# A change to a kernel

A Trainium2 kernel in Tile for eight cores. Each change is traced through the code before it is run; then its result is given, and at the end why.

## The inputs

From the reference program:

~~~python
kernel_name = 'mk_seq_preln_d1_jaxref_r4_1d669d'
~~~

The reference program's inputs, by name, type and shape, before any split over the cores:

~~~text
L0_attn_x: bfloat16 [8, 1024, 256]
L0_attn_ln_g: bfloat16 [256]
L0_attn_ln_b: bfloat16 [256]
L0_attn_W_in: bfloat16 [256, 1024]
L0_attn_conv_w: bfloat16 [512, 1, 4]
L0_attn_conv_b: bfloat16 [512]
L0_attn_W_xproj: bfloat16 [512, 96]
L0_attn_W_dt: bfloat16 [64, 512]
L0_attn_b_dt: bfloat16 [512]
L0_attn_A_log: bfloat16 [512, 16]
L0_attn_D_param: bfloat16 [512]
L0_attn_W_out: bfloat16 [512, 256]
L0_ffn_Wg: bfloat16 [256, 8]
L0_ffn_bg: bfloat16 [8]
L0_ffn_W1: bfloat16 [8, 256, 512]
L0_ffn_b1: bfloat16 [8, 512]
L0_ffn_W2: bfloat16 [8, 512, 256]
L0_ffn_b2: bfloat16 [8, 256]
L0_ffn_gamma: bfloat16 [256]
L0_ffn_beta: bfloat16 [256]
~~~

## The kernel

This version passes the check below. Parts that the changes do not touch are left out, as marked.

~~~python
import contextlib
from concourse import mybir
from concourse.masks import make_identity
F = mybir.ActivationFunctionType
A = mybir.AluOpType
BF = mybir.dt.bfloat16
F32 = mybir.dt.float32
ET = mybir.EngineType
TCS = [256, 256, 256, 128, 128]
NCH = len(TCS)
OFF = [sum(TCS[:i]) for i in range(NCH)]
NTS = [t // 128 for t in TCS]
# ... lines 13 to 19 stand in the diff
EPS = 1e-5
def input_shard_spec():
    return {"L0_attn_x": (("core_a", "core_b", "hbm"), None, None)}
def kernel(tc, ins, outs):
    nc = tc.nc
    V, S, P, T = nc.vector, nc.scalar, nc.gpsimd, nc.tensor
    out = outs[0]
    p = {k.replace("L0_", ""): v for k, v in ins.items()}
    x = p["attn_x"]
    events = []
    def at(t, f, *a):
        events.append((t, len(events), f, a))
    with contextlib.ExitStack() as es:
        cst = es.enter_context(tc.sbuf_pool(name="cst", bufs=1))
        sb = es.enter_context(tc.sbuf_pool(name="sb", bufs=2))
        ps = es.enter_context(tc.psum_pool(name="ps", bufs=1))
        def mm():
            return ps.tile([128, 512], F32, name="mm", tag="m", bufs=6)
# ... lines 38 to 42 left out
        cwr = sb.tile([1, 2048], BF, name="cwr", tag="dg", bufs=4)
# ... lines 44 to 50 left out
        for nm, ap, eng in (("g", p["attn_ln_g"], nc.sync), ("b", p["attn_ln_b"], nc.sync), ("cb", p["attn_conv_b"], nc.scalar), ("bdt", p["attn_b_dt"], nc.sync), ("D", p["attn_D_param"], nc.sync)):
            k = ap.shape[0] // 128
            eng.dma_start(out=rows[r0:r0 + k, :], in_=ap[:].rearrange("(k q) -> k q", q=128))
# ... lines 54 to 63 left out
        I = cst.tile([128, 128], BF, name="I")
# ... lines 65 to 71 left out
        cws = sb.tile([128, 4, 512], BF, name="cws", tag="Cb", bufs=4)
# ... lines 73 to 87 left out
        st = [dict() for _ in range(NCH)]
# ... lines 89 to 91 left out
        def consts0():
# ... lines 93 to 96 left out
            make_identity(nc, I[:])
        at(-5.0, consts0)
        def warm(n):
            pt = ps.tile([128, 512], F32, name="acc", tag="acc", bufs=1)
            for i in range(n):
                T.matmul(pt[:], lhsT=nk[:, 0:128], rhs=nk[:], start=True, stop=True)
        def vecs():
            pr = mm()
            T.matmul(pr[:, 0:16], lhsT=rows[:, :], rhs=I[:16, :16], start=True, stop=True)
            V.tensor_copy(vec[:], pr[:, 0:16])
        def cwp(k):
            pt = mm()
            T.matmul(pt[:], lhsT=ones[:], rhs=cwr[:].rearrange("o (c k) -> o k c", k=4)[:, k, :], start=True, stop=True)
            S.activation(cws[:, k, :], pt[:], F.Copy)
# ... lines 111 to 113 left out
        def late_loads(after):
            def ld(name, shape, src):
                t = cst.tile(shape, BF, name=name)
                i = nc.sync.dma_start(out=t[:], in_=src)
# ... lines 118 to 125 left out
            ld("bg", [1, 8], p["ffn_bg"][:].rearrange("(a d) -> a d", a=1))
            ld("W1", [128, 8, 2, 512], p["ffn_W1"][:, :, :].rearrange("e (k q) f -> q e k f", q=128))
            ld("W2", [128, 8, 4, 256], p["ffn_W2"][:, :, :].rearrange("e (k q) f -> q e k f", q=128))
        def lateconst():
            V.tensor_copy(I2[:], I[:].rearrange("q (t o) -> q t o", o=1).broadcast_to([128, 128, 2]))
            P.tensor_scalar(sel[:], I[0:32, 0:32], 1.0 / 256, None, A.mult)
            P.tensor_copy(sel1[:], I[0:8, 0:8].rearrange("q (e o) -> q e o", o=1).broadcast_to([8, 8, 128]))
            for k in range(4):
                P.tensor_scalar(dD[:, k, :], I[:], col("D", k), None, A.mult)
        def w1fold(lo, hi):
            if lo == 0:
                cell["fold"] = mm()
                T.matmul(cell["fold"][:, 0:32], lhsT=W["b1"][:, :], rhs=sel[:], start=True, stop=False, skip_group_check=True)
            for j in range(4 * lo, 4 * hi):
                for kt in range(2):
                    T.matmul(cell["fold"][:, j:j + 1], lhsT=W["W1"][:, j // 4, kt, j % 4 * 128:(j % 4 + 1) * 128], rhs=nk[:, 0:1], start=False, stop=j == 31 and kt == 1, skip_group_check=True)
# ... lines 142 to 149 stand in the diff
            S.activation(vt[:], cell["fold2"][:32, 0:128], F.Copy)
            cell["vd"] = nc.dram_tensor("vdram", [32, 128], BF)
            nc.sync.dma_start(out=cell["vd"][:, :], in_=vt[:])
        def w1fold4(e):
            nc.gpsimd.dma_start(out=W["W1"][:, e, :, :], in_=cell["vd"][4 * e:4 * e + 4, :].rearrange("(p o a) f -> p o (a f)", p=1, o=1).broadcast_to([128, 2, 512]), accum_op=A.add)
        def pstat(lo, hi):
            for b in range(lo, hi):
                V.bn_stats(bs[:, b, :], xt[:, b, :])
# ... lines 158 to 166 stand in the diff
            for b in range(lo, hi):
                i = V.tensor_scalar(h[:, b, :], xt[:, b, :], q[:, 0, b:b + 1], qk[:, 0, b:b + 1], A.mult, A.add)
            return i
        def pxr(lo, hi):
            V.tensor_scalar(qk[:, 1, lo:hi], q[:, 1, lo:hi], 1.0, None, A.add)
            V.scalar_tensor_tensor(qk[:, 2, lo:hi], mv[:, lo:hi, 0], -1.0, q[:, 1, lo:hi], A.mult, A.mult)
            for b in range(lo, hi):
                V.tensor_scalar(xr[:, b, :], xt[:, b, :], qk[:, 1, b:b + 1], qk[:, 2, b:b + 1], A.mult, A.add)
        def phT(c, cell):
            pt = mm()
            for k in range(2):
                for b in range(2):
                    T.matmul(pt[:, k * 256 + b * 128:k * 256 + (b + 1) * 128], lhsT=h[:, 2 * c + b, k * 128:(k + 1) * 128], rhs=I[:], start=True, stop=True)
            cell["hT", c] = pt
        def phT2(c, cell):
            for k in range(2):
                V.tensor_scalar(hT[:, k, 4 + c * 256:260 + c * 256], cell["hT", c][:, k * 256:(k + 1) * 256], col("g", k), col("b", k), A.mult, A.add)
        def pu(c, kp, cell):
            pt = mm()
            t0 = c * 256
            for kk in range(2):
                k = 2 * kp + kk
                i = 0
                for tap in range(4):
                    for kt in range(2):
                        T.matmul(pt[:, kk * 256:(kk + 1) * 256], lhsT=Wc[tap][:, kt, k * 128:(k + 1) * 128], rhs=hT[:, kt, 1 + tap + t0:257 + tap + t0], start=i == 0, stop=i == 7)
                        i += 1
            cell["u", c, kp] = pt
        def pu2(c, kp, cell, func):
            for kk in range(2):
                k = 2 * kp + kk
                S.activation(u[:, k, c * 256:(c + 1) * 256], cell["u", c, kp][:, kk * 256:(kk + 1) * 256], func, bias=col("cb", k))
        def pz(c, kp, cell):
            pt = mm()
            for kk in range(2):
                k = 2 * kp + kk
                for kt in range(2):
                    T.matmul(pt[:, kk * 256:(kk + 1) * 256], lhsT=Win[:, kt, 512 + k * 128:512 + (k + 1) * 128], rhs=hT[:, kt, 4 + c * 256:260 + c * 256], start=kt == 0, stop=kt == 1)
            cell["z", c, kp] = pt
        def pz2(c, kp, cell, func):
            S.activation(z[:, 2 * kp:2 * kp + 2, c * 256:(c + 1) * 256], cell["z", c, kp][:].rearrange("q (k t) -> q k t", k=2), func)
        def pdbc(c, cell):
            ts = slice(c * 256, (c + 1) * 256)
# ... lines 210 to 216 stand in the diff
            cell["dbc", c], cell["pB", c] = pt, pb
        def pdbc2(c, cell):
            ts = slice(c * 256, (c + 1) * 256)
            dbc = sb.tile([96, 256], BF, name="dbc")
            V.tensor_copy(dbc[:], cell["dbc", c][:96, :256])
            V.tensor_copy(Bt[:, 2 * c:2 * c + 2, :], cell["pB", c][:, :32].rearrange("q (b n) -> q b n", n=16))
            cell["dbcs", c] = dbc
            nc.sync.dma_start(out=cdram[:, ts], in_=dbc[80:96, :])
        def pdt(c, kp, cell):
            pt = mm()
            for kk in range(2):
                k = 2 * kp + kk
                T.matmul(pt[:, kk * 256:(kk + 1) * 256], lhsT=Wdt[:, k * 128:(k + 1) * 128], rhs=cell["dbcs", c][0:64, :], start=True, stop=True)
            cell["dt", c, kp] = pt
        def pdt2(c, kp, cell, func):
            for kk in range(2):
                k = 2 * kp + kk
                S.activation(dl[:, k, c * 256:(c + 1) * 256], cell["dt", c, kp][:, kk * 256:(kk + 1) * 256], func, bias=col("bdt", k))
        def aneg():
            S.activation(Aneg[:], Alog[:], F.Exp)
        def aneg2():
            V.tensor_scalar(Aneg[:], Aneg[:], -1.0, None, A.mult)
        def q0(c):
            d = st[c]
            o, n = OFF[c], TCS[c]
            d["du"] = sb.tile([128, 4, 256], BF, name="du", bufs=1)
            d["duT"] = sb.tile([128, 2, 512], BF, name="duT")
            V.tensor_tensor(d["du"][:, :, :n], dl[:, :, o:o + n], u[:, :, o:o + n], A.mult)
        def qT(c, b):
            d = st[c]
            pt = mm()
            for k in range(4):
                T.matmul(pt[:, k * 128:(k + 1) * 128], lhsT=d["du"][:, k, b * 128:(b + 1) * 128], rhs=I[:], start=True, stop=True)
            d["pT", b] = pt
        def qT2(c, b):
            if c == 0 and b == 0:
                V.tensor_copy(st[c]["duT"][:, b, :], st[c]["pT", b][:])
            else:
                S.activation(st[c]["duT"][:, b, :], st[c]["pT", b][:], F.Copy)
        def qg(c, b, lo=0, hi=8):
            if lo == 0:
                st[c].setdefault("dg", {})[b] = sb.tile([128, 8, 128, 2], BF, name="dg", tag="dg", bufs=4)
            V.tensor_tensor(
                st[c]["dg"][b][:, lo:hi], I2[:].rearrange("q t (o l) -> q o t l", o=1).broadcast_to([128, hi - lo, 128, 2]),
                Bt[:, OFF[c] // 128 + b, 2 * lo:2 * hi].rearrange("q (h o l) -> q h o l", o=1, l=2).broadcast_to([128, hi - lo, 128, 2]), A.mult)
        def qa0(c):
            a0 = sb.tile([128, 4, NST], F32, name="a0")
            V.tensor_tensor(a0[:], Aneg[:], dl[:, :, OFF[c]:OFF[c] + 1].broadcast_to([128, 4, NST]), A.mult)
            st[c]["a0"] = a0
        def qa1(c):
            S.activation(st[c]["a0"][:], st[c]["a0"][:], F.Exp)
        def qC(c):
            n = TCS[c]
            w = 2048 // n
            st[c]["Cb"] = []
            for j in range(16 // w):
                t = sb.tile([128, 2048], BF, name="Cb", tag="Cb", bufs=4)
                nc.sync.dma_start(out=t[:].rearrange("q (n t) -> q n t", t=n), in_=cdram[w * j:w * j + w, OFF[c]:OFF[c] + n].rearrange("(a n) t -> a n t", a=1).broadcast_to([128, w, n]))
                st[c]["Cb"].append(t)
        NR = 12
        def un(c, i):
            return i // UPK[c], SPU[c] * (i % UPK[c])
        def sbegin(c):
            d = st[c]
            d["carry"] = sb.tile([128, 4, NST], BF, name="carry")
            d["yz"] = sb.tile([128, 4, 256], BF, name="yz")
            if c == 0:
                pairs = [cst.tile([128, 1024], BF, name=f"rg{i}") for i in range(NR // 2)]
                W["ring"] = [pairs[i // 2][:, i % 2 * 512:i % 2 * 512 + 512] for i in range(NR)]
                for t in pairs:
                    V.memset(t[:].rearrange("q (n t) -> q n t", n=4)[:, :, 0:1], 0.0)
                fl = [xt[:].rearrange("q b d -> q (b d)")[:, i * 1024:(i + 1) * 1024] for i in range(2)]
                fl += [w[:].rearrange("q k c -> q (k c)") for w in Wc] + [Win[:, i, :] for i in range(2)] + [hT[:, i, 0:1024] for i in range(2)]
                W["a34"] = fl + [t[:] for t in pairs]
        def sexp(c, i):
            k, n0 = un(c, i)
            n = TCS[c]
            if c == 3:
                a = W["a34"][i]
                for j in range(4):
                    S.activation(a.rearrange("q (h s t) -> q h s t", h=2, t=128)[:, :, j, 1:], dl[:, k, OFF[c]:OFF[c] + 256].rearrange("q (h t) -> q h t", t=128)[:, :, 1:], F.Exp, scale=Aneg[:, k, n0 + j:n0 + j + 1])
                S.activation(a.rearrange("q (s t) -> q s t", t=128)[:, :, 0:1], zz[:].rearrange("q (n o) -> q n o", o=1), F.Copy)
                return
            a = W["ring"][(GU[c] + i) % NR].rearrange("q (n t) -> q n t", t=n)
            for j in range(SPU[c]):
                S.activation(a[:, j, 1:], dl[:, k, OFF[c] + 1:OFF[c] + n], F.Exp, scale=Aneg[:, k, n0 + j:n0 + j + 1])
        def scorr(c, k):
            st[c]["corr", k] = sb.tile([128, NST], BF, name="corr")
            P.tensor_tensor(st[c]["corr", k][:], st[c]["a0"][:, k, :], st[c - 1]["carry"][:, k, :], A.mult)
        def sm(c, i):
# ... lines 307 to 310 left out
            for j in range(SPU[c]):
                for b in range(NTS[c]):
                    n = n0 + j
                    ops.append((j * TCS[c] + b * 128, 128, d["duT"][:, b, k * 128:(k + 1) * 128], d["dg"][b][:, n // 2, :, n % 2]))
                if c > 0:
                    ops.append((j * TCS[c], 1, I[:], d["corr", k][:, n0 + j:n0 + j + 1]))
            for jj, (o, wd, lt, rh) in enumerate(ops):
                T.matmul(m[:, o:o + wd], lhsT=lt, rhs=rh, start=jj == 0, stop=jj == len(ops) - 1, skip_group_check=True)
            d["m", i] = m
        def sscan(c, i):
# ... lines 321 to 323 left out
            if c < 3:
                V.tensor_tensor_scan(d["s", i // 4][:, i % 4, :], W["ring"][(GU[c] + i) % NR], d["m", i][:], 0.0, A.mult, A.add)
            else:
                V.tensor_tensor_scan(d["s", i // 4][:, i % 4, :], W["a34"][i][:, (c - 3) * 512:(c - 2) * 512], d["m", i][:], 0.0, A.mult, A.add)
        def sr(c, i):
            d = st[c]
            k, n0 = un(c, i)
            n = TCS[c]
            r = sb.tile([128, 512], BF, name="r", bufs=6)
            eng = V if (i % 8 == 5 and c == 0) or (c == NCH - 1 and i in (11, 13, 15)) else P
            o = n0 * n % 2048
            eng.tensor_tensor(r[:], d["s", i // 4][:, i % 4, :], d["Cb"][n0 * n // 2048][:, o:o + 512], A.mult)
            d["r", i] = r
            if i % 4 == 3 and c + 1 < NCH:
                lo = SPU[c] * (i // 4 * 4 % UPK[c])
                P.tensor_copy(d["carry"][:, k, lo:lo + 4 * SPU[c]], d["s", i // 4][:].rearrange("q a (n t) -> q (a n) t", t=n)[:, :, n - 1])
        def sy(c, i):
            d = st[c]
            k, n0 = un(c, i)
            n, g = TCS[c], SPU[c]
            if i % 16 == 0:
                d["y"] = ps.tile([128, 512], F32, name="y", tag="y", bufs=1)
                for e in range(g):
                    T.matmul(d["y"][:, e * n:(e + 1) * n], lhsT=dD[:, k + e, :], rhs=u[:, k + e, OFF[c]:OFF[c] + n], start=e == 0, stop=False, skip_group_check=True)
            for j in range(g):
                T.matmul(d["y"][:, (k % g) * n:(k % g + 1) * n], lhsT=I[:], rhs=d["r", i][:, j * n:(j + 1) * n], start=False, stop=i % 16 == 15 and j == g - 1, skip_group_check=True)
        def syz(c, kp):
            d = st[c]
            n, g = TCS[c], SPU[c]
            V.tensor_tensor(d["yz"][:, g * kp:g * kp + g, :n], d["y"][:].rearrange("q (k t) -> q k t", k=g), z[:, g * kp:g * kp + g, OFF[c]:OFF[c] + n], A.mult)
        def ln_stats(c, src):
            d = st[c]
            NT, n = NTS[c], TCS[c]
            b_ = sb.tile([128, 2, 6], F32, name="bst2")
            m_ = sb.tile([128, 2, 2], F32, name="mv2")
            d["lq"] = sb.tile([128, 2, 2], F32, name="lq")
            d["lm"] = m_
            for b in range(NT):
                V.bn_stats(b_[:, b, :], src(b))
# ... lines 363 to 368 stand in the diff
            NT, n = NTS[c], TCS[c]
            V.scalar_tensor_tensor(d["lq"][:, 1, :NT], d["lm"][:, :NT, 0], -1.0, d["lq"][:, 0, :NT], A.mult, A.mult)
        def m1(c):
            d = st[c]
            NT, n = NTS[c], TCS[c]
            pt = mm()
            for b in range(NT):
                o = pt[:, b * 256:(b + 1) * 256]
                for k in range(4):
                    T.matmul(o, lhsT=d["yz"][:, k, b * 128:(b + 1) * 128], rhs=W["Wout"][:, k, :], start=k == 0, stop=False)
                T.matmul(o, lhsT=I[:], rhs=xr[:, OFF[c] // 128 + b, :], start=False, stop=True)
            d["p1"] = pt
        def m1b(c):
            d = st[c]
            NT, n = NTS[c], TCS[c]
            d["x2"] = sb.tile([128, 2, 256], F32, name="x2", bufs=1)
            S.activation(d["x2"][:].rearrange("q b d -> q (b d)")[:, :NT * 256], d["p1"][:, :NT * 256], F.Copy)
        def m2(c):
            d = st[c]
            NT, n = NTS[c], TCS[c]
            d["xf"] = sb.tile([128, 2, 256], BF, name="xf")
            d["x2b"] = sb.tile([128, 2, 256], BF, name="x2b")
            for b in range(NT):
                if c < NCH - 1:
# ... lines 393 to 398 stand in the diff
            NT, n = NTS[c], TCS[c]
            pt = mm()
            for k in range(2):
                for b in range(NT):
                    T.matmul(pt[:, k * n + b * 128:k * n + (b + 1) * 128], lhsT=d["xf"][:, b, k * 128:(k + 1) * 128], rhs=I[:], start=True, stop=True)
            d["p3"] = pt
        def m3b(c):
            d = st[c]
            NT, n = NTS[c], TCS[c]
            d["xfT"] = sb.tile([128, 2, 256], BF, name="xfT")[:, :, :n]
            d["xfp"] = sb.tile([128, 2, 256], BF, name="xfp")[:, :, :n]
            if c < NCH - 1:
                S.activation(d["xfT"], d["p3"][:, :2 * n].rearrange("q (k t) -> q k t", k=2), F.Copy)
            else:
                V.tensor_copy(d["xfT"], d["p3"][:, :2 * n].rearrange("q (k t) -> q k t", k=2))
            S.activation(d["xfp"], d["p3"][:, :2 * n].rearrange("q (k t) -> q k t", k=2), F.Copy, bias=1.0)
        def m4(c):
            d = st[c]
            NT, n = NTS[c], TCS[c]
            pt = mm()
            for b in range(NT):
                for k in range(2):
                    T.matmul(pt[:, b * 8:b * 8 + 8], lhsT=d["xfT"][:, k, b * 128:(b + 1) * 128], rhs=W["Wg"][:, k, :], start=k == 0, stop=False)
                T.matmul(pt[:, b * 8:b * 8 + 8], lhsT=ones[:], rhs=W["bg"][:], start=False, stop=True)
            d["p4"] = pt
        def m4b(c):
            d = st[c]
            NT, n = NTS[c], TCS[c]
            nt = NT
# ... lines 428 to 435 left out
        def m4e(c):
            d = st[c]
            S.activation(d["ex"], d["ex"], F.Exp)
        def m4c(c):
            d = st[c]
            NT, n = NTS[c], TCS[c]
            nt = NT
            w = sb.tile([128, 2, 8], F32, name="w")[:, :nt]
            sm_ = sb.tile([128, 2, 1], F32, name="sm")[:, :nt]
# ... lines 445 to 450 left out
        def m5(c):
            d = st[c]
            NT, n = NTS[c], TCS[c]
            pw = mm()
            for b in range(NT):
                T.matmul(pw[:8, b * 128:(b + 1) * 128], lhsT=d["wb"][:, b, :], rhs=I[:], start=True, stop=True)
            d["pw"] = pw
        def m5b(c):
            d = st[c]
            NT, n = NTS[c], TCS[c]
            d["wT"] = sb.tile([8, 256], BF, name="wT")[:, :n]
            V.tensor_copy(d["wT"], d["pw"][:8, :n])
            if not QUICK[c]:
                dr = nc.dram_tensor(f"wdram{c}", [8, n], BF)
                nc.sync.dma_start(out=dr[:, :], in_=d["wT"])
                d["wB"] = sb.tile([128, 8, 256], BF, name="wB", bufs=1)[:, :, :n]
                nc.sync.dma_start(out=d["wB"], in_=dr[:, :].rearrange("(o e) t -> o e t", o=1).broadcast_to([128, 8, n]))
        def m6(c):
            d = st[c]
            NT, n = NTS[c], TCS[c]
            tag = "acc" if c < NCH - 1 else "y"
            d["acc"] = ps.tile([128, 512], F32, name=tag, tag=tag, bufs=1)
            for b in range(NT):
                o = d["acc"][:, b * 256:(b + 1) * 256]
                T.matmul(o, lhsT=d["wT"][:, b * 128:(b + 1) * 128], rhs=W["b2"][:], start=b == 0, stop=False, skip_group_check=True)
                T.matmul(o, lhsT=I[:], rhs=d["xf"][:, b, :], start=False, stop=False, skip_group_check=True)
        def wsel(c, e):
            n, g = TCS[c], SPU[c]
            pt = mm()
            for j in range(g):
                T.matmul(pt[:, j * n:(j + 1) * n], lhsT=sel1[:, e + j, :], rhs=st[c]["wT"], start=True, stop=True)
                st[c]["ws", e + j] = pt[:, j * n:(j + 1) * n]
            st[c]["wp", e] = pt
        def wselb(c, e):
            n, g = TCS[c], SPU[c]
            if e == 0:
                st[c]["wB"] = sb.tile([128, 8, 256], BF, name="wB", bufs=1)[:, :, :n]
            S.activation(st[c]["wB"][:, e:e + g, :], st[c]["wp", e][:].rearrange("q (j t) -> q j t", t=n), F.Copy)
        def mxe(c, e):
            d = st[c]
            n = TCS[c]
            xe = sb.tile([128, 2, 256], BF, name="xe", bufs=3)
            src = d["ws", e] if c == NCH - 1 else d["wB"][:, e, :]
            V.tensor_tensor(xe[:, :, :n], d["xfp"], src.rearrange("q (a t) -> q a t", a=1).broadcast_to([128, 2, n]), A.mult)
            d["xe", e] = xe
        def mw1(c, e, fp):
            d = st[c]
            n, g = TCS[c], SPU[c]
            pt = mm() if c < NCH - 1 or e % 2 else ps.tile([128, 512], F32, name="m", tag="m", bufs=6)
            for ff in range(g):
                fi = g * fp + ff
                for kt in range(2):
                    T.matmul(pt[:, ff * n:(ff + 1) * n], lhsT=W["W1"][:, e, kt, fi * 128:(fi + 1) * 128], rhs=d["xe", e][:, kt, :n], start=kt == 0, stop=kt == 1)
            d["ph", e, fp] = pt
        def mrelu(c, e, fp):
            d = st[c]
            hh = sb.tile([128, 512], BF, name="hh", bufs=4)
            if (c == NCH - 1 and e % 2):
                V.tensor_scalar(hh[:], d["ph", e, fp][:], 0.0, None, A.max)
            else:
                S.activation(hh[:], d["ph", e, fp][:], F.Relu)
            d["hh", e, fp] = hh
        def mw2(c, e, fp):
            d = st[c]
            n, g = TCS[c], SPU[c]
            last = e == 7 and fp == 4 // g - 1
            for b in range(NTS[c]):
                for ff in range(g):
                    T.matmul(d["acc"][:, b * 256:(b + 1) * 256], lhsT=d["hh", e, fp][:, ff * n + b * 128:ff * n + (b + 1) * 128], rhs=W["W2"][:, e, g * fp + ff, :], start=False, stop=last and b == NTS[c] - 1 and ff == g - 1, skip_group_check=True)
        def m9(c):
            d = st[c]
            NT, n = NTS[c], TCS[c]
            o = sb.tile([128, 2, 256], BF, name="o")
            d["o"] = o
            for b in range(NT):
                if c < NCH - 1:
                    S.activation(o[:, b, :], d["acc"][:, b * 256:(b + 1) * 256], F.Identity, scale=d["lq"][:, 0, b:b + 1], bias=d["lq"][:, 1, b:b + 1])
                else:
                    V.tensor_scalar(o[:, b, :], d["acc"][:, b * 256:(b + 1) * 256], d["lq"][:, 0, b:b + 1], d["lq"][:, 1, b:b + 1], A.mult, A.add)
        def m10(c):
            d = st[c]
            NT, n = NTS[c], TCS[c]
            o = d["o"]
            E = P if c < NCH - 1 else V
            E.tensor_tensor(o[:, :NT], o[:, :NT], W["gam"][:].rearrange("q (o d) -> q o d", o=1).broadcast_to([128, NT, 256]), A.mult)
            E.tensor_tensor(o[:, :NT], o[:, :NT], d["x2b"][:, :NT], A.add)
        def gather(c):
            d = st[c]
            NT, n = NTS[c], TCS[c]
            ev = sb.tile([128, 4096], BF, name="ev", bufs=1)[:, :8 * NT * 256].rearrange("q (r f) -> q r f", r=8)
            with tc.collective(replica_groups=[list(range(8))], shared_outs=[ev], sems=1) as cc:
                (recv,) = cc.sems
                cc.remote_dma_broadcast_einops(ev, d["o"][:].rearrange("q b d -> q (b d)")[:, :NT * 256], remote_sem=recv, repeat="R p f -> S p R f")
                cc.wait_inc(recv, 16, acquire=[ev])
            for b in range(NT):
                for hf in range(2 if c == NCH - 1 else 1):
                    w = 8 if c < NCH - 1 else 4
                    (nc.scalar if hf else nc.sync).dma_start(
                        out=out[hf * w:hf * w + w, OFF[c] + b * 128:OFF[c] + (b + 1) * 128, :].rearrange("r q d -> q r d"), in_=ev[:, hf * w:hf * w + w, b * 256:(b + 1) * 256])
        cell = {}
        at(-4.9, warm, 8)
        for k in range(4):
            at(-4.8 + .01 * k, cwp, k)
        at(-4.7, aneg)
# ... lines 555 to 560 stand in the diff
        at(-4.25, warm, 7)
        at(-3.84, aneg2)
        for i in range(8):
            at(-4.2 + 0.01 * i + (.2 if i > 3 else 0), wcmul, i)
        at(-4.1, phT2, 0, cell)
        at(-3.85, lateconst)
        for kp in range(2):
            at(-3.8 + .2 * kp, pu, 0, kp, cell)
            at(-3.7 + .2 * kp, pu2, 0, kp, cell, F.Silu)
        at(-3.2, pdbc, 0, cell)
        at(-3.15, pdbc2, 0, cell)
        for kp in range(2):
            at(-3.1 + .1 * kp, pdt, 0, kp, cell)
            at(-3.05 + .1 * kp, pdt2, 0, kp, cell, F.Softplus)
        at(-2.9, qC, 0)
# ... lines 576 to 694 stand in the diff
~~~

## The check

Each version is built for the chip and then run in the instruction-level simulator with its race detector on. The run must end, and the outputs must be finite and agree with the reference within bounds. A version can fail by a data race, a semaphore race, a deadlock, NaN or inf, wrong values, a read of memory that it has not written, or a refusal by the build. The simulator fills memory that was never written with NaN and refuses most reads of bytes that still belong to an earlier tile. Tile gives a tile its slot at its first write; tiles of one tag take their slots in the order in which the code first writes them, while other ready work may be reordered; a deadlock over slots is found when the kernel is built. The race detector takes semaphore waits and drains, with what follows from them, as order. Queue order serves between TensorE's matmuls and transposes, except in the row-tile case below; on another engine it does not order a compute instruction's write after an earlier compute instruction's read, whatever the distance. It also counts as data races, when nothing orders them, two engines on one PSUM bank and 32-partition quadrant, reads included; two matmuls from different row tiles of one tiling mode into one bank and quadrant; and two Pool instructions in which different Q7 cores both read or both write the same 16 partitions, the cores being counted from each operand's start partition. A wait on an engine's compute instruction covers its earlier compute instructions. Most reads of SBUF or PSUM bytes last written under another tensor's name are refused, padding included.

## Change 1, to the kernel above

~~~diff
--- before.py
+++ after.py
@@ -13,7 +13,7 @@
 SPU = [512 // t for t in TCS]
 UPK = [16 // k for k in SPU]
 NUS = [4 * k for k in UPK]
-QUICK = [False, True, True, True, True]
+QUICK = [True] * 5
 GU = [sum(NUS[:i]) for i in range(NCH + 1)]
 NST = 16
 SEQ = 1024
@@ -142,8 +142,10 @@
         def w1fold2():
             v = cst.tile([128, 32], BF, name="fv")
             S.activation(v[:], cell["fold"][:, 0:32], F.Copy)
-            pt = mm()
-            T.matmul(pt[:32, 0:128], lhsT=v[:], rhs=I[:], start=True, stop=True)
+            cell["fv"] = v
+        def w1fold2b():
+            pt = mm()
+            T.matmul(pt[:32, 0:128], lhsT=cell["fv"][:], rhs=I[:], start=True, stop=True)
             cell["fold2"] = pt
         def w1fold3():
             vt = cst.tile([32, 128], BF, name="fvt")
@@ -158,9 +160,11 @@
             for b in range(lo, hi):
                 V.bn_aggr(mv[:, b, :], bs[:, b, :])
             V.tensor_scalar(q[:, 0, lo:hi], mv[:, lo:hi, 1], 1.0 + EPS, EPS * EPS, A.mult, A.add)
+        def ppow(lo, hi):
             P.tensor_tensor(q[:, 0, lo:hi], q[:, 0, lo:hi], mhalf[:, :hi - lo], A.pow)
         def pq1(lo, hi):
             V.tensor_scalar(q[:, 1, lo:hi], mv[:, lo:hi, 1], EPS, None, A.add)
+        def pq1p(lo, hi):
             P.tensor_tensor(q[:, 1, lo:hi], q[:, 1, lo:hi], mhalf[:, :hi - lo], A.pow)
         def ph(lo, hi):
             V.scalar_tensor_tensor(qk[:, 0, lo:hi], mv[:, lo:hi, 0], -1.0, q[:, 0, lo:hi], A.mult, A.mult)
@@ -210,7 +214,7 @@
             pt = mm()
             for k in range(4):
                 T.matmul(pt[:96, :256], lhsT=Wxp[:, k, :], rhs=u[:, k, ts], start=k == 0, stop=k == 3)
-            pb = mm()
+            pb = pt[:, 256:288]
             for b in range(2):
                 for k in range(4):
                     T.matmul(pb[:, b * 16:(b + 1) * 16], lhsT=u[:, k, c * 256 + b * 128:c * 256 + (b + 1) * 128], rhs=Wxp[:, k, 64:80], start=k == 0, stop=k == 3)
@@ -363,6 +367,9 @@
             for b in range(NT):
                 V.bn_aggr(m_[:, b, :], b_[:, b, :])
             V.tensor_scalar(d["lq"][:, 0, :NT], m_[:, :NT, 1], EPS, None, A.add)
+        def ln_pow(c):
+            d = st[c]
+            NT, n = NTS[c], TCS[c]
             P.tensor_tensor(d["lq"][:, 0, :NT], d["lq"][:, 0, :NT], mhalf[:, :NT], A.pow)
         def ln_nb(c):
             d = st[c]
@@ -393,6 +400,9 @@
                     S.activation(d["xf"][:, b, :], d["x2"][:, b, :], F.Identity, scale=d["lq"][:, 0, b:b + 1], bias=d["lq"][:, 1, b:b + 1])
                 else:
                     V.tensor_scalar(d["xf"][:, b, :], d["x2"][:, b, :], d["lq"][:, 0, b:b + 1], d["lq"][:, 1, b:b + 1], A.mult, A.add)
+        def m2b(c):
+            d = st[c]
+            NT, n = NTS[c], TCS[c]
             P.tensor_tensor(d["x2b"][:, :NT], d["x2"][:, :NT], W["bet"][:].rearrange("q (o d) -> q o d", o=1).broadcast_to([128, NT, 256]), A.add)
         def m3(c):
             d = st[c]
@@ -555,6 +565,7 @@
         at(-4.6, pstat, 0, 2)
         def phf():
             late_loads(ph(0, 2))
+        at(-4.55, ppow, 0, 2)
         at(-4.5, phf)
         at(-4.4, vecs)
         at(-4.3, phT, 0, cell)
@@ -576,119 +587,223 @@
         at(-2.8, qg, 0, 0, 0, 8)
         at(-2.8, qg, 0, 1, 0, 3)
         at(-2.7, q0, 0)
-        at(0.05, qg, 0, 1, 3, 8)
         for b in range(2):
             at(-2.2 + .02 * b, qT, 0, b)
             at(-2.15 + .02 * b, qT2, 0, b)
         at(-2.1, sbegin, 0)
+        tasks = {}
+        def key(f, a):
+            return (f.__name__,) + tuple(v for v in a if isinstance(v, int))
+        def task(pr, eng, dur, f, *a, deps=(), acq=(), rel=(), lat=0.0, fset=None, lock=None, k=None):
+            k = k or key(f, a)
+            assert k not in tasks, k
+            tasks[k] = dict(pr=pr, eng=eng, dur=dur, f=f, a=a, deps=[d for d in deps if d], acq=acq, rel=rel, lat=lat, fset=fset, lock=lock)
+        free = dict(m=6, mlead=4, s=3, r=6, y=1, acc=1, hh=4, xe=3, wB=1, x2=1, du=0, duT=1, dg=1, corr=2, Cb=1, a0=2)
         U = 1.5
         TT = [U * GU[c] for c in range(NCH + 1)]
-        L = U * 32
+        GRP = [0, 1, 2, 3, 3]
+        def unit(g):
+            c = max(j for j in range(NCH) if GU[j] <= g)
+            return c, g - GU[c]
         for c in range(NCH):
-            T0 = TT[c]
-            if c > 0:
-                at(T0 - 16 * U, sbegin, c)
-                for k in range(4):
-                    at(T0 + U * (UPK[c] * k - 3.2), scorr, c, k)
-            for i in range(NUS[c]):
+            T0, g, n = TT[c], GRP[c], NUS[c]
+            for k in range(4):
+                if c > 0:
+                    last = UPK[c] * (k + 1) - 1
+                    pk = [("sr", c - 1, i) for i in range(UPK[c - 1] * k, UPK[c - 1] * (k + 1)) if i % 4 == 3]
+                    task(T0 + U * (UPK[c] * k - 4), "Pool", .15, scorr, c, k, deps=[("qa1", c)] + pk, acq=["corr"], rel=["a0"] if k == 3 else ())
+            for i in range(n):
                 t = T0 + U * i
-                if c < 4:
-                    at(max(t - U * (NR - 1.6), -2.0) if c < 3 else T0 + U * (1.25 * i - 9), sexp, c, i)
-                at(max(t - U * 2.6, -1.9), sm, c, i)
-                at(t, sscan, c, i)
-                at(t + 0.3, sr, c, i)
-                lag = U * (3.2 if c < NCH - 1 else max(1.8, 3.3 - .15 * i))
-                at(t + lag + (1.7 if i == 16 else 0.21 if i == 17 else 0), sy, c, i)
+                k = i // UPK[c]
+                if c < 3:
+                    gu = GU[c] + i - NR
+                    task(max(t - U * 10, -2.0 + .01 * i), "ACT", .8, sexp, c, i, fset="exp", deps=[("pdt2", g, k // 2) if g else None, ("sscan",) + unit(gu) if gu >= 0 else None])
+                elif c == 3:
+                    dp = [("pxr", 7, 8)] if i < 2 else [("pz", 3, 1), ("pu", 3, 1)] if i < 10 else [("sscan", 2, 21 + 2 * (i - 10)), ("sscan", 2, 20 + 2 * (i - 10))]
+                    task(T0 + U * (1.2 * i - 10), "ACT", 1.7, sexp, c, i, fset="exp", deps=dp + [("pdt2", 3, 0), ("pdt2", 3, 1)])
+                task(t - U * 2.6, "PE", .36, sm, c, i, acq=["m", "mlead"], rel=["corr"] if c and i % UPK[c] == UPK[c] - 1 else (), deps=([("qT2", c, b) for b in range(NTS[c])] if c else []) + [("qg", c, b) + ((3, 8) if c == 0 and b else ()) for b in range(NTS[c]) if c or (b == 1 and i % 8 > 2)] + [("scorr", c, k) if c else None])
+                if i == n - 1:
+                    tasks["sm", c, i]["rel"] = list(tasks["sm", c, i]["rel"]) + ["duT"] + ["dg"]
+                task(t, "DVE", 1.12, sscan, c, i, deps=[("sexp", min(c, 3), i), ("sm", c, i)], acq=["s"] if i % 4 == 0 else (), rel=["m", "mlead"])
+                onv = (i % 8 == 5 and c == 0) or (c == NCH - 1 and i in (11, 13, 15))
+                task(t + 0.3, "DVE" if onv else "Pool", .35 if onv else 1.11 + (.3 if i % 4 == 3 else 0), sr, c, i, deps=[("sscan", c, i), ("qC", c) if c else None] + [("sr", c, j) for j in (i - 1, i - 2, i - 3) if i % 4 == 3], acq=["r"], rel=(["s"] if i % 4 == 3 else []) + (["Cb"] if i == n - 1 else []))
+                task(t + 3, "PE", .3 + (.35 if i % 16 == 0 else 0), sy, c, i, deps=[("sr", c, i), ("sy", c, i - 1) if i else None], acq=["y"] if i % 16 == 0 else (), rel=["r"])
                 if i % 16 == 15:
-                    at(t + lag + (2.4 if i == 15 and c < 3 else 1.4), syz, c, i // 16)
+                    task(t + 3.2, "DVE", .6, syz, c, i // 16, deps=[("sy", c, i), ("pz2", g, 0), ("pz2", g, 1)], rel=["y"])
         def timeP(c, t):
-            at(t, phT, c, cell)
-            at(t + 1.2, phT2, c, cell)
+            task(t, "PE", .35, phT, c, cell, deps=[("ph", 2 * c, 2 * c + 2)], acq=["m"])
+            task(t + 1.2, "DVE", .92, phT2, c, cell, deps=[("phT", c)], rel=["m"])
             for kp in range(2):
-                at(t + 2.6 + 2.4 * kp, pu, c, kp, cell)
-                at(t + 8.0 + .01 * kp, pu2, c, kp, cell, F.Silu)
-                at(t + 7.2 + 1.4 * kp, pz, c, kp, cell)
-                at(t + 8.8 + .2 * kp, pz2, c, kp, cell, F.Silu)
-            at(t + 12.3, pdbc, c, cell)
-            at(t + 14.5, pdbc2, c, cell)
+                task(t + 2.6 + 2.4 * kp, "PE", 2.3, pu, c, kp, cell, deps=[("phT2", c), ("phT2", c - 1) if c > 1 else None], acq=["m"])
+                task(t + 6.0 + .01 * kp, "ACT", .72, pu2, c, kp, cell, F.Silu, deps=[("pu", c, 0), ("pu", c, 1), ("pz", c, 0)], rel=["m"], fset="silu", lock=("silu", c))
+                task(t + 5.0 + 1.4 * kp, "PE", .57, pz, c, kp, cell, deps=[("phT2", c)], acq=["m"])
+                task(t + 6.2 + .2 * kp, "ACT", .5, pz2, c, kp, cell, F.Silu, deps=[("pz", c, kp)], rel=["m"], fset="silu", lock=("silu", c))
+            task(t + 7.3, "PE", .75, pdbc, c, cell, deps=[("pu2", c, 0), ("pu2", c, 1)], acq=["m"])
+            task(t + 7.5, "DVE", .45, pdbc2, c, cell, deps=[("pdbc", c)], rel=["m"])
             for kp in range(2):
-                at(t + 15.7 + .5 * kp, pdt, c, kp, cell)
-                at(t + 17.5 + .01 * kp, pdt2, c, kp, cell, F.Softplus)
-        def timeQ(c, tC):
-            at(tC, qC, c)
-            T0 = TT[c]
-            at(T0 - 12, q0, c)
+                task(t + 7.7 + .5 * kp, "PE", .32, pdt, c, kp, cell, deps=[("pdbc2", c)], acq=["m"])
+                task(t + 8.5 + .01 * kp, "ACT", .72, pdt2, c, kp, cell, F.Softplus, deps=[("pdt", c, 0), ("pdt", c, 1)], rel=["m"], fset="softplus", lock=("sp", c))
+        def timeQ(c):
+            g, T0 = GRP[c], TT[c]
+            task(T0 - 20, "SP", 0, qC, c, deps=[("pdbc2", g)], acq=["Cb"], lat=7.0)
+            task(T0 - 12, "DVE", .6 if NTS[c] == 2 else .34, q0, c, deps=[("pdt2", g, 0), ("pdt2", g, 1)], acq=["du", "duT"])
             for b in range(NTS[c]):
-                at(T0 - 10.5 + .3 * b, qT, c, b)
-                at(T0 - 9 + .3 * b, qT2, c, b)
-                at(T0 - 11 + 3.2 * b, qg, c, b)
-            at(T0 - 10.0, qa0, c)
-            at(T0 - 8.0, qa1, c)
-        def z0():
-            for kp in range(2):
-                pz2(0, kp, cell, F.Silu)
-        at(0.1, pstat, 2, 4)
-        at(1.6, ph, 2, 4)
-        timeP(1, 3.0)
+                task(T0 - 11.5, "PE", .3, qT, c, b, deps=[("q0", c)], acq=["m"], rel=["du"] if b == NTS[c] - 1 else ())
+                task(T0 - 11, "ACT", .48, qT2, c, b, deps=[("qT", c, b)], rel=["m"])
+                task(T0 - 11 + 3 * b, "DVE", 1.14, qg, c, b, deps=[("pdbc2", g)], acq=["dg"] if b == 0 else ())
+            task(T0 - 10.0, "DVE", .14, qa0, c, deps=[("pdt2", g, 0), ("pdt2", g, 1)], acq=["a0"])
+            task(T0 - 9.5, "ACT", .2, qa1, c, deps=[("qa0", c)], fset="exp")
+        task(0.0, "DVE", .8, qg, 0, 1, 3, 8)
         for kp in range(2):
-            at(3.0 + 8.7 + .2 * kp, pz, 0, kp, cell)
-            at(3.0 + 9.1 + .2 * kp, pz2, 0, kp, cell, F.Silu)
-        at(12.1, pstat, 4, 8)
-        at(14.0, ph, 4, 8)
+            task(9.0, "PE", .57, pz, 0, kp, cell, acq=["m"])
+            task(9.5, "ACT", .5, pz2, 0, kp, cell, F.Silu, deps=[("pz", 0, kp)], rel=["m"], fset="silu", lock=("silu", 1))
+        for j in range(1, 4):
+            t = (0.1, 0.1, 8, 20)[j]
+            task(t, "DVE", .95, pstat, 2 * j, 2 * j + 2)
+            task(t, "Pool", .68, ppow, 2 * j, 2 * j + 2, deps=[("pstat", 2 * j, 2 * j + 2)])
+            task(t + .1, "DVE", .6, ph, 2 * j, 2 * j + 2, deps=[("ppow", 2 * j, 2 * j + 2)])
+        timeP(1, 1.0)
         timeP(2, 24.0)
-        timeQ(1, 20.0)
-        timeQ(2, TT[1] + 10)
-        timeQ(3, TT[2] + 20)
-        timeQ(4, TT[3] + 2)
-        at(30.0, pq1, 0, 8)
+        timeP(3, 50.0)
+        for c in range(1, NCH):
+            timeQ(c)
+        task(25, "DVE", .08, pq1, 0, 8, deps=[("pstat", 6, 8)])
+        task(25, "Pool", .7, pq1p, 0, 8, deps=[("pq1", 0, 8)])
         for b in range(8):
-            at(33.0 + U * b, (lambda b=b: pxr(b, b + 1)))
-        timeP(3, L + 1.0)
-        at(36.0, w1fold, 0, 8)
-        at(38.5, w1fold2)
-        at(40.0, w1fold3)
+            task(28.0 + U * b, "DVE", .4, pxr, b, b + 1, deps=[("pq1p", 0, 8)])
+        for j in range(8):
+            task(24.0 + j, "PE", .5, w1fold, j, j + 1, acq=["m"] if j == 0 else (), deps=[("w1fold", j - 1, j) if j else ("at", 20)])
+        task(34, "ACT", .13, w1fold2, deps=[("w1fold", 7, 8)], rel=["m"])
+        task(34, "PE", .1, w1fold2b, deps=[("w1fold2",)], acq=["m"])
+        task(34, "ACT", .2, w1fold3, deps=[("w1fold2b",)], rel=["m"], lat=2.5)
         for e in range(8):
-            at(46.0 + 1.5 * e, w1fold4, e)
-        def timeM(c, t, dte, span):
+            task(42 + 3.0 * e, "Pool", 1.0, w1fold4, e, deps=[("w1fold3",)], lat=4.0)
+        def timeM(c):
             last = c == NCH - 1
-            at(t, m1, c)
-            if last:
-                at(t + .5, lambda: ln_stats(c, lambda b: st[c]["p1"][:, b * 256:(b + 1) * 256]))
-                hops = (.8, 1.8, 2.0, 2.5, 3.0, 3.4, 4.2, 4.5, 5.0, 5.5, 6.0, 6.5)
-            else:
-                at(t + 3.3, lambda: ln_stats(c, lambda b: st[c]["x2"][:, b, :]))
-                hops = (1.3, 6.3, 7.2, 8.8, 10.0, 11.5, 13.7, 14.6, 17.0, 18.0, 20.0, dte - 1.9)
-                if QUICK[c]:
-                    hops = tuple(.8 * v for v in hops[:-1]) + hops[-1:]
-            for dt, f in zip(hops, (m1b, ln_nb, m2, m3, m3b, m4, m4b, m4e, m4c, m5, m5b, m6)):
-                at(t + dt, f, c)
-            te = t + dte
-            x, y = (1.2, 1.7) if last else (2.0, 2.4)
-            nf = 4 // SPU[c]
+            t = TT[c + 1] + 3
+            NT = NTS[c]
+            two = NT == 2
+            task(t, "PE", .7 * NT, m1, c, deps=[("syz", c, j) for j in range(NUS[c] // 16)] + [("pxr", OFF[c] // 128 + b, OFF[c] // 128 + b + 1) for b in range(NT)], acq=["m"])
+            task(t, "ACT", .27 * NT, m1b, c, deps=[("m1", c), ("ln_stats", c) if last else None], rel=["m"], acq=["x2"])
+            src = "p1" if last else "x2"
+            def lnx():
+                ln_stats(c, lambda b: st[c]["p1"][:, b * 256:(b + 1) * 256] if last else st[c]["x2"][:, b, :])
+            task(t, "DVE", .45 * NT + .15, lnx, deps=[("m1", c) if last else ("m1b", c)], k=("ln_stats", c))
+            task(t, "Pool", .68, ln_pow, c, deps=[("ln_stats", c)])
+            task(t, "DVE", .1, ln_nb, c, deps=[("ln_pow", c)])
+            task(t, "DVE" if last else "ACT", .4 * NT, m2, c, deps=[("ln_nb", c), ("m1b", c)])
+            task(t, "Pool", .6 * NT, m2b, c, deps=[("m2", c)], rel=["x2"])
+            task(t, "PE", .16 * NT, m3, c, deps=[("m2", c)], acq=["m"])
+            task(t, "ACT", .5 * NT, m3b, c, deps=[("m3", c)], rel=["m"])
+            task(t, "PE", .15 * NT, m4, c, deps=[("m3b", c)], acq=["m"])
+            task(t, "DVE", .6, m4b, c, deps=[("m4", c)], rel=["m"])
+            task(t, "ACT", .11, m4e, c, deps=[("m4b", c)], fset="exp")
+            task(t, "DVE", .8, m4c, c, deps=[("m4e", c)])
+            task(t, "PE", .1 * NT, m5, c, deps=[("m4c", c)], acq=["m"])
+            task(t, "DVE", .2 + .08 * NT, m5b, c, deps=[("m5", c)], rel=["m"])
+            task(t + .2, "PE", .3 * NT, m6, c, deps=[("m5b", c)], acq=["y" if last else "acc"])
+            g = SPU[c]
+            span = (4.0, 4.0, 2.5, 1.2, 1.1)[c]
             for e in range(8):
-                s = te + span * e
-                if last and e % SPU[c] == 0:
-                    at(s - x - .2, wsel, c, e)
-                elif QUICK[c] and e % SPU[c] == 0:
-                    at(t + 17 + .35 * e, wsel, c, e)
-                    at(t + 18 + .35 * e, wselb, c, e)
-                at(s - x, mxe, c, e)
+                s_ = t + 10 + span * e
+                if e % g == 0:
+                    task(t + .1 * e, "PE", .3, wsel, c, e, deps=[("m5b", c)], acq=["m"] + (["wB"] if e == 0 and not last else []))
+                    if not last:
+                        task(t + .1 * e, "ACT", .48, wselb, c, e, deps=[("wsel", c, e)], rel=["m"])
+                task(s_ - 3, "DVE", .34, mxe, c, e, deps=[("wsel" if last else "wselb", c, e // g * g), ("m3b", c), ("mxe", c, e - 1) if e else None], acq=["xe"], rel=(["m"] if last and e % g == g - 1 else []) + (["wB"] if e == 7 and not last else []))
+                nf = 4 // g
                 for fp in range(nf):
-                    at(s + fp * span / nf, mw1, c, e, fp)
-                    at(s + fp * span / nf + .7, mrelu, c, e, fp)
-                    at(s + fp * span / nf + y, mw2, c, e, fp)
-            tf = te + 7 * span + (nf - 1) * span / nf + y + (.6 if last else 1.2)
-            at(tf, lambda: ln_stats(c, lambda b: st[c]["acc"][:, b * 256:(b + 1) * 256]))
-            at(tf + (.5 if last else 2.2), ln_nb, c)
-            at(tf + (.6 if last else 3.2), m9, c)
-            at(tf + (.7 if last else 5.0), m10, c)
-            print("MoE", c, round(t, 1), round(te, 1), round(tf, 1), [round(v, 1) for v in TT])
-            return tf + (1 if last else 7)
+                    pv = ("mw1", c, e, fp - 1) if fp else ("mw1", c, e - 1, nf - 1) if e else None
+                    task(s_, "PE", .6, mw1, c, e, fp, deps=[("mxe", c, e), ("w1fold4", e), pv], acq=["m"], rel=["xe"] if fp == nf - 1 else ())
+                    v = last and e % 2
+                    task(s_, "DVE" if v else "ACT", .6 if v else .48, mrelu, c, e, fp, deps=[("mw1", c, e, fp)], acq=["hh"], rel=["m"])
+                    pv = ("mw2", c, e, fp - 1) if fp else ("mw2", c, e - 1, nf - 1) if e else None
+                    task(s_, "PE", .57, mw2, c, e, fp, deps=[("mrelu", c, e, fp), ("m6", c), pv], rel=["hh"])
+            def lna():
+                ln_stats(c, lambda b: st[c]["acc"][:, b * 256:(b + 1) * 256])
+            def lnap():
+                ln_pow(c)
+            def lnan():
+                ln_nb(c)
+            t2 = t + 10
+            task(t2, "DVE", .45 * NT + .15, lna, deps=[("mw2", c, 7, 4 // g - 1), ("m2", c)], k=("lna", c))
+            task(t2, "Pool", .68, lnap, deps=[("lna", c)], k=("lnap", c))
+            task(t2, "DVE", .1, lnan, deps=[("lnap", c)], k=("lnan", c))
+            task(t2, "DVE" if last else "ACT", .45 * NT, m9, c, deps=[("lnan", c)], rel=["y" if last else "acc"])
+            task(t2, "DVE" if last else "Pool", .4 * NT if last else 1.15 * NT, m10, c, deps=[("m9", c), ("m2b", c)])
+            task(t2 + (0 if last else 6), "Pool", .1, gather, c, deps=[("m10", c), ("gather", c - 1) if c else None], lat=4.0)
         for c in range(NCH):
-            tM = TT[c + 1] - U + U * (3.2 if c < NCH - 1 else 1.8) + 1.4 + (.6 if c == NCH - 1 else 1.2)
-            te = timeM(c, tM, [30.0, 21.3, 21.3, 21.0, 8.0][c], [3.4, 3.1, 1.75, 0.9, 1.1][c])
-            at(te, gather, c)
+            timeM(c)
+        done = {("at", 20): 20.0}
+        avail = dict(ACT=0.0, DVE=2.2, PE=2.0, Pool=0.0, SP=0.0)
+        fset, lock = "exp", None
+        locks = {}
+        for k, v in tasks.items():
+            if v["lock"]:
+                locks.setdefault(v["lock"], set()).add(k)
+            for d in v["deps"]:
+                assert d in tasks or d in done, (k, d)
+        pools = {r: [0.0] * n for r, n in free.items()}
+        pools["du"] = [0.0]
+        left = set(tasks)
+        order = []
+        used = {}
+        while left:
+            best = None
+            for k in left:
+                v = tasks[k]
+                if v["eng"] == "ACT" and lock and v["lock"] != lock and (v["fset"] or v["lock"]):
+                    continue
+                ready = avail[v["eng"]]
+                ok = True
+                for d in v["deps"]:
+                    if d not in done:
+                        ok = False
+                        break
+                    ready = max(ready, done[d])
+                if not ok:
+                    continue
+                for r in v["acq"]:
+                    if not pools[r]:
+                        ok = False
+                        break
+                    ready = max(ready, min(pools[r]))
+                if not ok:
+                    continue
+                c_ = (ready, v["pr"])
+                if best is None or c_ < best[0]:
+                    best = (c_, k, ready)
+            assert best, sorted(left, key=lambda k: tasks[k]["pr"])[:20]
+            ready0 = best[2]
+            k = best[1]
+            v = tasks[k]
+            dur = v["dur"]
+            if v["eng"] == "ACT" and v["fset"] and v["fset"] != fset:
+                dur += 1.28
+                fset = v["fset"]
+            for r in v["acq"]:
+                pools[r].remove(min(pools[r]))
+            end = ready0 + dur
+            avail[v["eng"]] = end
+            done[k] = end + .22 + v["lat"]
+            for r in v["rel"]:
+                pools[r].append(end + .2)
+            if v["lock"]:
+                lock = v["lock"]
+                locks[lock].discard(k)
+                if not locks[lock]:
+                    lock = None
+            left.discard(k)
+            order.append((ready0, len(order), v["f"], v["a"], k))
+        print("MODEL", round(max(done.values()), 1), [round(done["sscan", c, 0], 1) for c in range(NCH)], round(done["sscan", 4, 15], 1))
         events.sort(key=lambda e: e[:2])
+        order.sort(key=lambda e: e[:2])
         with tc.manual_schedule(engines={ET.Activation, ET.DVE, ET.PE, ET.Pool}):
             for _, _, f, a in events:
                 f(*a)
+            for _, _, f, a, k in order:
+                if k[0] == "qa0" or k[:3] == ("sexp", 0, 0):
+                    pass
+                if k[0] == "qa0":
+                    sbegin(k[1])
+                f(*a)
~~~

### Trace

1. Hunks in order.
 - `QUICK = [True] * 5`: chunk 0 takes `wselb` into `wB` (tag wB, bufs=1) and no longer uses `wdram0`.
 - `w1fold2` splits. `fv` passes through `cell["fv"]`, and the second matmul moves to `w1fold2b`.
 - `ppow`, `pq1p`, `ln_pow` and `m2b` become separate Pool functions (q, lq, x2b).
 - `pb = pt[:, 256:288]` replaces a second `mm()`, so both projections share one PSUM bank.
 - An event `ppow(0, 2)` is added at -4.55.
 - The steady state becomes a list scheduler with counters for m, mlead, s, r, y, acc, hh, xe, wB, x2, du, duT, dg, corr, Cb and a0. It sets program order on ACT, DVE, PE and Pool, and `sbegin` runs before each `qa0`.

2. Shared bank in `pdbc`: does a `start` destroy the first group? The group on `pt[:96, :256]` runs k=0..3 and stops at k==3. Then b=0 starts on columns 256:272 and clears the written-bits of the bank's four quadrants. The Trainium skill's PSUM page says a start clears bits, not data, so columns 0:256 keep their sums. b=0 stops before b=1 starts on 272:288, so no open group is cleared. `pdbc2` reads `[:96, :256]` and `pb[:, :32]` on DVE after both groups. Both belong to one tile, so Tile orders same-bank accesses of two engines. Closed.

3. Split functions: does each value exist before its reader?
 - q: `pstat(0,2)` at -4.6, `ppow` at -4.55, `phf` at -4.5. For j=1..3, `ppow` depends on `pstat` and `ph` on `ppow`.
 - `pq1(0,8)` depends on `pstat(6,8)`. The other two pstat tasks on DVE have smaller priorities and no dependencies, so they come earlier. `pq1p` then `pxr` follow.
 - lq: `ln_stats`, `ln_pow`, `ln_nb`, `m2` form a dependency chain, as do `lna`, `lnap`, `lnan`, `m9`. `lna` depends on `("m2", c)`, so rebinding `d["lq"]` cannot overtake m2.
 - `m10` depends on `m2b`, and `w1fold3` on `w1fold2b`. Closed.

4. Does emission order respect the dependencies? A task's `ready` is at least `done[d]`, which is the predecessor's end + .22, so sorting on `ready0` keeps order. A resource taken again carries end+.2, so its releaser also comes first. Ties have undefined set order: `qT(c,0)` and `qT(c,1)` share T0-11.5, and only b=1 releases du. The next q0 is a chunk away, so nothing is overtaken.

5. Ring and overlay indices. UPK=[8,8,8,4,4], NUS=[32,32,32,16,16], GU=[0,32,64,96,112,128].
 - `sexp(0,12)`: gu=0 waits for `sscan(0,0)`. `sexp(1,0)`: gu=20 waits for `sscan(0,20)`, and (32+0)%12 = 8 = 20%12.
 - For c==3, i=10 uses pair 0 (slots 0 and 1). It waits for `sscan(2,20)` and (2,21), which are (64+20)%12 = 0 and 1. i=15 waits for 30 and 31, slots 10 and 11.
 - i<2 overlays xt and waits for `pxr(7,8)`. Earlier pxr calls have the same readiness and lower priority numbers. i=2..9 overlay Wc, Win and hT and wait for `pz(3,1)` and `pu(3,1)`; the pdt2(3) dependency implies the rest of the chunk's readers.
 - Chunk 4 uses key `("sexp", min(c,3), i)`, and the second half of each a34 tile was written by the chunk 3 call. Closed.

6. dg of chunk 0: `qg(0,1,0,3)` writes h 0..2 and the task (3,8) writes the rest. `sm(0,i)` reads h = i%8 and depends on the task when i%8>2. The first trip (h 0), i=3 (h 3) and i=31 (h 7) are all covered.

7. PSUM slots: m=6, y=1 and acc=1 make eight banks. Every `mm()` in a task has acq m, and its last reader has rel m: fold until `w1fold2`, fold2 until `w1fold3`, p1 of the last chunk until `m1b`, which follows `ln_stats`. The last chunk's wsel is held until mxe e=3 or e=7. `mlead=4` leaves two slots beside sm. The language material describes allocation from a free pool, which the counters imitate. Closed.

8. SBUF counters.
 - Cb has four slots. Chunk 0 takes two and cws frees its own, so `Cb=1` admits chunk 1, and chunk 2 waits for chunk 0.
 - dg has four slots with cwr done early, so `dg=1` is one pair.
 - hh 4, xe 3, r 6, x2 1 and wB 1 match their `bufs`. The bufs of `s` stand in left-out lines.

9. Can `wselb(c, 2)` run before `wselb(c, 0)` creates `st[c]["wB"]`? Only `wsel(c, 0)` acquires wB. Later ones need only m5b and m, so an occupied wB would let them pass. Chunk 2 to 3 is tightest: `mxe(2,7)` has priority 147+10+17.5-3 = 171.5 and needs `mw1(2,4)`. `m5b(3)` stands behind about 13 chained tasks starting near 171, roughly 9 µs. The margin is a few µs by estimate. Chunks 0 to 1 and 1 to 2 have 48 µs spacing. Not closed exactly, but it leans to safe.

10. Some tags without counters (lq, mv2, x2b, xfp, yz, o; bufs=2): can a third tile be wanted too soon on an in-order engine?
 - lq: `lna(c)` follows mw2(c), hence m6(c). For chunks 0 to 3 that needs acc from m9(c-1), so two of their lna are never live together. `lna(4)` follows m2(4), so at most two lq live.
 - x2b: `m2b(4)` would need `m10(2)` emitted first, both on Pool. MoE 2 has priorities up to 174.5, below those of sm(4, i) for i ≥ 7, while `m2b(4)` needs all of chunk 4's scan (192 and later) plus LN. Order is favourable by several µs, though not certain.
 - yz(2) against m1(0): far apart.

11. Could the lock ("silu",1) strand the model? `pz2(0,0)` may take it while `pu2(1)` waits for `pz(1,0)`. That needs one m slot, which sscan frees as long as the ring holds finished sexp (12 ahead). pu costs 4.6 µs, so the 12 entries outlast it by estimate.

12. `QUICK` for chunk 0: wB is written by wselb for e=0,2,4,6 in two-expert slices, so all eight are covered before `mxe` through its `wselb` dependency. `m5b` now skips the DRAM path cleanly.

13. Weighing: no data race or value error appears, since Tile supplies the synchronization and operands keep legal engines. The remaining risk is program order against slots, in steps 9 to 11, where estimated margins are positive but narrow. The riskiest new access is `pb` inside the bank of `pt`; it closes on `stop=k == 3` before the next start. The forecast is a pass, with a slot deadlock the main alternative.

Verdict before the run: it passes the check (chance of passing: 63 in 100).

### Result

The version passed the check.

## Why change 1 passed

A near version deadlocked:

~~~text
concourse.bass_interp.DeadlockException: Deadlock detected!
Tile Cb_1459 (needed by I-1460, InstDMACopy from kernel.py::278) is waiting for a slot of tag 'Cb' (without tag= or offset=, a tile's tag is its name) of pool 'sb' (bufs=4); all of that tag's slots are held by Cb_627, Cb_629, Cb_975, Cb_977.
Tile dg_1645 (needed by I-1646, InstTensorTensor from kernel.py::263) is waiting for a slot of tag 'dg' (without tag= or offset=, a tile's tag is its name) of pool 'sb' (bufs=4); all of that tag's slots are held by dg_1049, dg_1300, dg_1325, dg_987.
[cut]
~~~

From that version to this one:

~~~diff
--- before.py
+++ after.py
@@ -599,5 +599,5 @@
             assert k not in tasks, k
             tasks[k] = dict(pr=pr, eng=eng, dur=dur, f=f, a=a, deps=[d for d in deps if d], acq=acq, rel=rel, lat=lat, fset=fset, lock=lock)
-        free = dict(m=6, mlead=4, s=3, r=6, y=1, acc=1, hh=4, xe=3, wB=1, x2=1, du=0, duT=1, dg=2, corr=2, Cb=2)
+        free = dict(m=6, mlead=4, s=3, r=6, y=1, acc=1, hh=4, xe=3, wB=1, x2=1, du=0, duT=1, dg=1, corr=2, Cb=1, a0=2)
         U = 1.5
         TT = [U * GU[c] for c in range(NCH + 1)]
@@ -612,5 +612,5 @@
                     last = UPK[c] * (k + 1) - 1
                     pk = [("sr", c - 1, i) for i in range(UPK[c - 1] * k, UPK[c - 1] * (k + 1)) if i % 4 == 3]
-                    task(T0 + U * (UPK[c] * k - 4), "Pool", .15, scorr, c, k, deps=[("qa1", c)] + pk, acq=["corr"])
+                    task(T0 + U * (UPK[c] * k - 4), "Pool", .15, scorr, c, k, deps=[("qa1", c)] + pk, acq=["corr"], rel=["a0"] if k == 3 else ())
             for i in range(n):
                 t = T0 + U * i
@@ -652,5 +652,5 @@
                 task(T0 - 11, "ACT", .48, qT2, c, b, deps=[("qT", c, b)], rel=["m"])
                 task(T0 - 11 + 3 * b, "DVE", 1.14, qg, c, b, deps=[("pdbc2", g)], acq=["dg"] if b == 0 else ())
-            task(T0 - 10.0, "DVE", .14, qa0, c, deps=[("pdt2", g, 0), ("pdt2", g, 1)])
+            task(T0 - 10.0, "DVE", .14, qa0, c, deps=[("pdt2", g, 0), ("pdt2", g, 1)], acq=["a0"])
             task(T0 - 9.5, "ACT", .2, qa1, c, deps=[("qa0", c)], fset="exp")
         task(0.0, "DVE", .8, qg, 0, 1, 3, 8)
~~~

The easiest break is a slot shortage in tags `Cb` and `dg`. Both have `bufs=4`. For n=256 a chunk takes two tiles of each: `w = 2048 // n` is 8, so `qC` makes 16//8 = 2 `Cb` tiles, and `qg` makes one `dg` tile per b. Chunk 0 takes its pair by `at(...)`, ahead of everything that the list scheduler places, yet its last `sr` and last `sm` tasks give that pair back. So `free` must count only the one other pair: `dg=1`, `Cb=1`. Chunk 2's `qC` and `qg(2, 0)` are then emitted after chunk 0's release. `qg(2, 1)` has no `acq` and no dependency on `qg(2, 0)`, so the counter does not place it.

The near version had `dg=2` and `Cb=2`. The model then allowed three pairs, six tiles, against four slots. The printed part of its message names those two tags: `Cb_1459` finds four `Cb` holders, and `dg_1645` finds four `dg` holders. The repair also adds a counter for `a0`, which takes the pool's `bufs=2`. The printed lines do not show whether `a0` took part, and no run separates the three counters.

The numbers suggest that chunk 3's tiles wait for the pairs of chunks 1 and 2. Chunk 0's `qg` calls directly follow its `qC`, yet no `dg` holder is numbered near `Cb_627`. After chunk 0's release the model let chunk 3 in while chunks 1 and 2 still held all four slots. Probably a `qg` placed early stands on DVE ahead of the `sscan` calls that free the `m` slots `sm` needs before the older `dg` pair can be released. The message prints only part of the cycle.

The deciding rule comes from the code's `bufs=4` and the message: when all of its tag's slots are held, a tile waits at its first write until an earlier tile of its tag is released. By the check's rules, such a deadlock is found when the kernel is built.

On a chip. No chip run of this version is shown, and a pass in the simulator leaves that open.

The trace in hindsight. The forecast was right. Step 8 decided it: "`Cb=1` admits chunk 1, and chunk 2 waits for chunk 0", and `dg=1` "is one pair". Both counts are right. But step 8 missed that only the `qg` call with `b == 0` acquires `dg`: the second tile of a pair is not counted, and the pass, not the counter, shows that its place did no harm.

One number is wrong. Step 10 says "all of chunk 4's scan (192 and later)". The scan tasks have priorities 168 to 190.5, and 192 is `TT[5]`. The conclusion survives, as `timeM(4)` starts at 195.

Step 10's "at most two lq live" is unproven: it never limits `ln_stats(4)` against `lna(2)` and `ln_stats(3)`.

Steps 9 to 11 rested on estimated times. The pass settles for this build that no `wB` name was missing, no uncounted tag blocked, and the lock did not strand the model. Step 8 left the `s` slots to omitted lines.

To carry over. When a hand-written scheduler counts slots to fix program order, subtract from each tag's `bufs` the tiles already held before the scheduler starts, in units of tiles per chunk, and check that those early holders' releases are counted once.
